# A change to a kernel

A Trainium2 kernel in raw Bass. Each change is traced through the code before it is run; then its result is given, and at the end why.

## The inputs

The reference program's inputs, by name, type and shape:

~~~text
x: float32 [8, 512, 1024]
ctx_512: float32 [8, 512, 256]
L0_ffn_select_weight: float32 [8, 1024, 8]
L0_ffn_select_mean_diff: float32 [8, 1024]
L0_ffn_imp_center: float32 [8]
L0_ffn_imp_slope: float32 [8]
L0_ffn_lora_update: float32 [8, 1024, 8]
L0_ffn_lora_degen: float32 [8, 1024, 8]
L0_ffn_bias_w: float32 [8, 1024]
L0_ffn_debias_w: float32 [8, 1024]
~~~

## The kernel

This version passes the check below. Parts that the changes do not touch are left out, as marked.

~~~python
import concourse.bass as bass
from concourse import mybir
from contextlib import ExitStack
def xattn_ffn(nc: bass.Bass, x, ctx_in, sel_w, sel_mu, imp_center, imp_slope, lora_up, lora_dn,
              bias_w, debias_w, out):
    f32, f16 = mybir.dt.float32, mybir.dt.float16
    ALU = mybir.AluOpType
    ACT = mybir.ActivationFunctionType
    AX = mybir.AxisListType
    P = 128
    B, S, E = x.shape
    CE = ctx_in.shape[2]
    D = 32
    KV = CE // D
    G = E // D // KV
    ST = S // P
    CB = CE // P
    NX, _, NS = sel_w.shape
    EC = E // P
    UNITS = B * KV
    TILES = B * ST
    EPS = 1e-5
    UP = 16.0
    EXP_SCALE = 1.0 / (UP * UP * D ** 0.5)
    SHIFT_UNIT = 4096.0
    NP3 = 3 * D
    STACK = NP3 + 1
    NE = NX * NS
    WC = 2 * NE + NX
    ONE_ROW = 96
    assert NE + NX <= ONE_ROW and G * D == P and S == 512 and NE + NX <= P
    q_scr = nc.dram_tensor("q_split", [B, 2, KV, P, S], f16, kind="Internal").ap()
    k_scr = nc.dram_tensor("k_split", [B, 2, CB, P, S], f16, kind="Internal").ap()
    o_scr = nc.dram_tensor("x_attended", [B, S, G, KV, D], f32, kind="Internal").ap()
    def wait(eng, sem, count):
        if not isinstance(count, int) or count > 0:
            eng.wait_ge(sem, count)
    with ExitStack() as keep:
        sem = lambda name: keep.enter_context(nc.semaphore(name))
        ident = keep.enter_context(nc.sbuf_tensor("ident", [P, P], f32))
        ones = keep.enter_context(nc.sbuf_tensor("ones", [P, P], f32))
        power = keep.enter_context(nc.sbuf_tensor("power", [P, 1], f32))
        consts_set, ident_set = sem("consts_set"), sem("ident_set")
        SLOTS = 4
        q_stack = keep.enter_context(nc.sbuf_tensor("q_stack", [STACK, SLOTS, G, S], f16))
        k_stack = keep.enter_context(nc.sbuf_tensor("k_stack", [STACK, SLOTS, S], f16))
        high_mem = keep.enter_context(nc.sbuf_tensor("high_mem", [P, SLOTS * S], f32))
        highs = high_mem[:].bitcast(f16).rearrange("p (k l s) -> p k l s", k=2, l=SLOTS)
        q_high, k_high = highs[:, 0], highs[:, 1]
# ... lines 50 to 52 left out
        def load_unit(sp, u):
            b, h, slot = u // KV, u % KV, u % SLOTS
            c, rows = h * D // P, slice(h * D % P, h * D % P + D)
            high = k_scr[b, 0, c, rows]
            if u > 0:
                sp.dma_start(q_high[:, slot], q_scr[b, 0, h]).then_inc(m_in[slot], 16)
                sp.dma_start(k_high[:, slot], high.unsqueeze(0).to_broadcast([G, D, S])).then_inc(m_in[slot], 16)
            by_group = lambda part: q_scr[b, part, h].rearrange("(g d) s -> d g s", d=D)
            for row, part in enumerate((0, 0, 1)):
                sp.dma_start(q_stack[row * D:(row + 1) * D, slot], by_group(part)).then_inc(s_in[slot], 16)
            for row, part in enumerate((0, 1, 0)):
                sp.dma_start(k_stack[row * D:(row + 1) * D, slot], k_scr[b, part, c, rows]).then_inc(s_in[slot], 16)
        GROUPS, EARLY = 4, 2
        xa_early = [keep.enter_context(nc.sbuf_tensor(f"xa{i}", [P, ST, E], f32)) for i in range(EARLY)]
        t_in = [sem(f"t_in{i}") for i in range(GROUPS * ST)]
        a_tiles = o_scr.rearrange("b (t p) g h d -> (b t) p (g h d)", p=P)
        kb = lambda name, shape: keep.enter_context(nc.sbuf_tensor(name, shape, f32))
        sel_sb = kb("sel_sb", [P, NX, EC, NS])
        upd_sb = kb("upd_sb", [P, NX, EC, NS])
        deg_sb = kb("deg_sb", [P, NX, EC, NS])
        deg_cols = kb("deg_cols", [P, EC, NE])
        mu_sb = kb("mu_sb", [P, NX, EC])
        deb_sb = kb("deb_sb", [P, NX, EC])
# ... lines 76 to 83 left out
        w_in, b_in, zeroed, prep, folded = sem("w_in"), sem("b_in"), sem("zeroed"), sem("prep"), sem("folded")
        down_turned, down_copied, cst_done = sem("down_turned"), sem("down_copied"), sem("cst_done")
        with ExitStack() as own:
            sb = lambda name, shape, dt: own.enter_context(nc.sbuf_tensor(name, shape, dt))
            BANKS, SUMS = 3, 3
            row_max = sb("row_max", [P, 2, G * ST], f32)
# ... lines 90 to 96 left out
            HALF = KV // 2
# ... lines 98 to 101 left out
            Q_PART, K_PART, PRODUCTS = KV * 2 * P, CB * 2 * P, 3 * NX * NS * EC
# ... lines 103 to 106 left out
            k_main = sb("k_parts", [P, 2, CB, 2 * P], f16)
            q_early = first_use[:, 0:Q_PART].bitcast(f16).rearrange("p (l h s) -> p l h s", l=2, h=KV)
            k_early = first_use[:, Q_PART:Q_PART + K_PART].bitcast(f16).rearrange("p (l c s) -> p l c s", l=2, c=CB)
            UPFRONT = 2 + ST
            x_tile = lambda n: xa_early[0][:, n - 2] if 2 <= n < UPFRONT else xin[:, n % 2]
            c_tile = lambda n: cin_early[:, n - 2] if 2 <= n < UPFRONT else cin[:, n % 2]
            q_parts_of = lambda n: q_early if n // 2 == 1 else q_main
            k_parts_of = lambda n: k_early if n // 2 == 1 else k_main
            stats = sb("stats", [P, 2, 2, 6], f32)
            mv = sb("mv", [P, 2, 2], f32)
# ... lines 117 to 119 left out
            psum = own.enter_context(nc.psum_tensor("psum", [P, 8, S], f32))
            s_ps, st_ps, o_ps = psum[:, 0:G], psum[:, G:G + BANKS], psum[:, G + BANKS]
            tail_mem = probs[:].rearrange("p s t g c -> p s (t g c)")
            as_tiles = lambda v: v.rearrange("p (t e) -> p t e", e=E)
            xa = xa_early + [as_tiles(tail_mem[:, s, 0:ST * E]) for s in range(2)]
            x_out = as_tiles(tail_mem[:, 1, ST * E:2 * ST * E])
# ... lines 126 to 133 left out
            z_sb = sb("z_sb", [P, ST, WC], f32)
            sq = sel_sb[:].rearrange("p n c s -> p (n c s)")[:, 0:ST * NE].rearrange("p (t m) -> p t m", t=ST)
            rows = upd_sb[:].rearrange("p n c s -> p (n c s)")[:, 0:12 * ST * NX].rearrange(
                "p (j t n) -> p j t n", j=12, t=ST)
            y_sq = sb("y_sq", [P, 2, ST], f32)
            top = sb("top", [P, 2, ST], f32)
            z_e = sb("z_e", [P, ST, NX], f32)
            x_scale = sb("x_scale", [P, GROUPS, ST], f32)
            skip_part = sb("skip_part", [P, ST], f32)
            shift_in = [sem("shift_in0"), sem("shift_in1")]
            v_sem = [sem("v_in0"), sem("v_in1")]
            a_out = [sem("a_out0"), sem("a_out1")]
            xo_in, o_scaled = [sem("xo_in0"), sem("xo_in1")], sem("o_scaled")
            max_scored, reduced, max_turned = sem("max_scored"), sem("reduced"), sem("max_turned")
            shift_made, scored, exped, pv_done = sem("shift_made"), sem("scored"), sem("exped"), sem("pv_done")
            front_done, back_done, den_done = sem("front_done"), sem("back_done"), sem("den_done")
            x_in = [sem("x_in0"), sem("x_in1")]
            x_first = [sem(f"x_first{i}") for i in range(UPFRONT)]
            first_in, early_out = sem("first_in"), sem("early_out")
            stats_done, mv_done, var_ready = sem("stats_done"), sem("mv_done"), sem("var_ready")
            rstd_done, xn_done = sem("rstd_done"), sem("xn_done")
            centred = sem("centred")
            turned, high_done, low_done = sem("turned"), sem("high_done"), sem("low_done")
            split_out = sem("split_out")
            o_taken, den_taken, inv_made, o_made = sem("o_taken"), sem("den_taken"), sem("inv_made"), sem("o_made")
            t_out = [sem(f"t_out{i}") for i in range(ST)]
            ln_chain, gate_chain = sem("ln_chain"), sem("gate_chain")
            var_ready3, rstd_done3, y_done = sem("var_ready3"), sem("rstd_done3"), sem("y_done")
            y_turned, yT_done, z_done = sem("y_turned"), sem("yT_done"), sem("z_done")
            z_read, e_ready, e_done, mix_done = sem("z_read"), sem("e_ready"), sem("e_done"), sem("mix_done")
            mix_turned, mixT_done, r_done, final = sem("mix_turned"), sem("mixT_done"), sem("r_done"), sem("final")
            block = own.enter_context(nc.Block())
            NSC = ST * G
            AHEAD = 2
            LEAD = ST + ST // 2
            live = lambda u: 0 <= u < UNITS
            stored = lambda pairs: 32 * (pairs - 1) if pairs > 1 else 32 * pairs
            maxima_at = lambda u, t: ((u * ST + t + LEAD) // ST, (t + LEAD) % ST)
            FIRST, PIECES = ST + 1, 3
            tile_of = lambda u: (u + AHEAD) // 2 + FIRST
            whole = lambda n: FIRST <= n < TILES
            BEGIN = ((0, 4, 9, 13, NSC), (0, 4, 8, 12, NSC))
            MIDST = ((2, 6, 11, 15), (2, 6, 10, 14))
            CENTRE_AT = (13, NSC)
            DOWN_AT, FOLD_AT = ((-AHEAD, ST - 1), (1 - AHEAD, 0)), (1 - AHEAD, ST - 1)
            filled = [("part", n, i) for n in range(FIRST) for i in range(PIECES)]
            for u in range(-AHEAD, UNITS + 2):
                for t in range(ST):
                    scores = [("score", u, n) for n in range(BEGIN[u % 2][t], BEGIN[u % 2][t + 1])] if live(u) else []
                    half = MIDST[u % 2][t] - BEGIN[u % 2][t]
                    if u % 2 == 1 and t < PIECES and whole(tile_of(u)):
                        filled.append(("part", tile_of(u), t))
                    filled += scores[:half]
                    if t == 2 and live(u + 1):
                        filled.append(("max", u + 1, 0))
                    filled += scores[half:]
                    if t == (ST - 1 if u % 2 == 1 else 2) and live(u - 1):
                        filled.append(("den", u - 1, 0))
            KEPT = {"score": 2, "max": 2, "den": (5, 5), "part": 6}
# ... lines 193 to 202 left out
            spare = [i for i in range(BANKS) if i != bank_of["den", UNITS - 1, 0]]
            y_ps = s_ps.rearrange("p (t c) s -> p t (c s)", t=2).rearrange("p t (c m) -> p t c m", m=P)
            z_ps = st_ps[:, spare[0]].rearrange("p (t w) -> p t w", t=2)
            mix_ps = st_ps[:, 1 - spare[0]].rearrange("p (t m) -> p t m", t=ST)
            pair = lambda first: psum[:, first:first + 2].rearrange("p a s -> p (a s)")
            r_ps = pair(G + BANKS - 1)
            LAST_R = 6
            SPREAD = {ST * B - LAST_R + i: (r_ps, pair(0), pair(2))[i % 3] for i in range(LAST_R)}
            result_bank = lambda n: SPREAD.get(n, r_ps)
            previous = lambda n: n - 3 if n - 3 in SPREAD else n - 1
            def x_landed(eng, n):
                if n < UPFRONT:
                    eng.wait_ge(x_first[n], 32)
                else:
                    eng.wait_ge(x_in[n % 2], 32 * ((n - UPFRONT) // 2 + 1))
            def steps(eng, body):
                for q in range(B + 1):
                    body(q, q % GROUPS, q < B, q > 0)
            o_tiles = out.rearrange("b (t p) e -> (b t) p e", p=P)
            @block.gpsimd
            def _(pool):
# ... lines 224 to 227 left out
                pool.affine_select(out=ident[:], in_=ident[:], compare_op=ALU.not_equal, fill=1.0,
                                   base=0, pattern=[[-1, P]], channel_multiplier=1
                                   ).then_inc(consts_set, 1)
                def inverse_root(n):
                    k = n % 2
                    wait(pool, var_ready, n + 1)
                    wait(pool, xn_done, n - 1)
                    pool.tensor_tensor(rstd[:, k:k + 1], var_eps[:, k:k + 1], power[:], ALU.pow
                                       ).then_inc(rstd_done, 1)
                pool.wait_ge(consts_set, 3)
                pool.memset(k_stack[NP3:STACK], SHIFT_UNIT).then_inc(rows_set, 1)
                pool.wait_ge(rows_set, 1)
                for n in range(3):
                    inverse_root(n)
                pool.memset(c_part[:], 0.0).then_inc(zeroed, 1)
                pool.memset(down[:], 0.0).then_inc(zeroed, 1)
                pool.memset(mix[:], 0.0).then_inc(zeroed, 1)
                for n in range(NX):
                    pool.memset(rank[:, n:n + 1], float(NX - n)).then_inc(zeroed, 1)
                pool.wait_ge(zeroed, 3 + NX)
                pool.memset(down[ONE_ROW:ONE_ROW + 1, :], 1.0).then_inc(zeroed, 1)
                pool.wait_ge(zeroed, 4 + NX)
                for n in range(3, FIRST):
                    inverse_root(n)
                pool.wait_ge(w_in, 80)
                for n, w in enumerate((sel_sb, upd_sb)):
                    pool.tensor_copy(w_all[:, :, n * NE:(n + 1) * NE].rearrange("p c (n s) -> p c n s", n=NX),
                                     w[:].rearrange("p n c s -> p c n s"))
                pool.tensor_copy(deg_cols[:].rearrange("p c (n s) -> p c n s", n=NX),
                                 deg_sb[:].rearrange("p n c s -> p c n s"))
                pool.tensor_scalar(w_all[:, :, 2 * NE:], mu_sb[:].rearrange("p n c -> p c n"), -2.0, None,
                                   ALU.mult).then_inc(prep, 1)
                inverse_root(FIRST)
                for n, (w, m) in enumerate(((sel_sb, mu_sb), (upd_sb, deb_sb))):
                    pool.tensor_tensor(prod[:, n], w[:].rearrange("p n c s -> p n s c"),
                                       m[:].unsqueeze(2).to_broadcast([P, NX, NS, EC]), ALU.mult)
                pool.tensor_scalar(prod[:, 2, :, 1, :], mu_sb[:], -1.0, None, ALU.mult).then_inc(prep, 1)
                pool.wait_ge(prep, 2)
                pool.tensor_tensor(prod[:, 2, :, 0, :], prod[:, 2, :, 1, :], mu_sb[:], ALU.mult).then_inc(prep, 1)
                pool.wait_ge(prep, 3)
                both, mean = prod[:, 0:2].rearrange("p k n s c -> p (k n s) c"), prod[:, 2, :, 0, :]
                for i, width in enumerate((4, 2, 1)):
                    for terms, total in ((both, c_part[:, 0:2 * NE]), (mean, c_part[:, 2 * NE:WC])):
                        sum_to = total.unsqueeze(2) if width == 1 else terms[:, :, 0:width]
                        last = pool.tensor_tensor(sum_to, terms[:, :, 0:width], terms[:, :, width:2 * width], ALU.add)
                    last.then_inc(prep, 1)
                    pool.wait_ge(prep, 4 + i)
                def normalise(u):
                    half, h = u // HALF % 2, u % HALF
                    wait(pool, inv_made, u + 1)
                    wait(pool, o_taken, u + 1)
                    turned_rows = o_t[:, u % 2].rearrange("p (a d) -> p a d", d=D)
                    pool.tensor_tensor(turned_rows, turned_rows,
                                       inv[:, u % 2].unsqueeze(2).to_broadcast([P, S // D, D]),
                                       ALU.mult).then_inc(o_scaled, 1)
                    wait(pool, xo_in[half], 16 * G * HALF * (u // KV + 1))
                    wait(pool, o_scaled, u + 1)
                    pool.tensor_tensor(o_all[:, half, :, h, :], o_all[:, half, :, h, :], turned_rows,
                                       ALU.add).then_inc(o_made, 1)
                def row_root(q, k, t):
                    n = ST * q + t
                    wait(pool, ln_chain, 2 * n + 2)
                    pool.tensor_scalar(var_eps3[:, t:t + 1], mv3[:, k, t, 1:2], EPS, None, ALU.add
                                       ).then_inc(var_ready3, 1)
                    wait(pool, var_ready3, n + 1)
                    pool.tensor_tensor(rstd3[:, k, t:t + 1], var_eps3[:, t:t + 1], power[:],
                                       ALU.pow).then_inc(rstd_done3, 1)
                    wait(pool, rstd_done3, 2 * n + 1)
                    pool.tensor_scalar(neg_mr[:, k, t:t + 1], mv3[:, k, t, 0:1], rstd3[:, k, t:t + 1], -1.0,
                                       ALU.mult, ALU.mult).then_inc(rstd_done3, 1)
                for u in range(-AHEAD, UNITS + 2):
# ... lines 299 to 307 left out
                    if u % 2 == 1 and whole(tile_of(u) + 1):
                        inverse_root(tile_of(u) + 1)
                    if u == UNITS - 1:
                        for t in range(ST):
# ... lines 312 to 320 left out
            def _(sp):
                def load_x(n):
                    b, t = n // ST, n % ST
                    last_use = n - UPFRONT if n < UPFRONT + 2 else n - 2
                    landed = x_first[n] if n < UPFRONT else x_in[n % 2]
                    if n >= UPFRONT:
                        sp.wait_ge(centred, last_use + 1)
                        sp.wait_ge(turned, PIECES * last_use + 1)
                    sp.dma_start(x_tile(n), x[b, t * P:(t + 1) * P, :]).then_inc(landed, 16)
                    sp.dma_start(c_tile(n), ctx_in[b, t * P:(t + 1) * P, :]).then_inc(landed, 16)
                def load_first_highs(pair):
                    last = 2 * pair + 1
                    cols = slice(2 * pair * P, 2 * (pair + 1) * P)
                    sp.wait_ge(high_done, PIECES * last + 2)
                    sp.dma_start(q_high[:, 0, cols], q_parts_of(last)[:, 0, 0, :]).then_inc(first_in, 16)
                    for g in range(G):
                        sp.dma_start(k_high[g * D:(g + 1) * D, 0, cols], k_parts_of(last)[0:D, 0, 0, :]
                                     ).then_inc(first_in, 16)
                def store_split(n):
                    b, cols = n // ST, slice((n - 1) % ST * P, (n % ST + 1) * P)
                    landed = early_out if n // 2 == 1 else split_out
                    wait(sp, low_done, PIECES * (n + 1))
                    sp.dma_start(q_scr[b, :, :, :, cols].rearrange("l h p s -> p (l h) s"),
                                 q_parts_of(n)[:].rearrange("p l h s -> p (l h) s")).then_inc(landed, 16)
                    sp.dma_start(k_scr[b, :, :, :, cols].rearrange("l h p s -> p (l h) s"),
                                 k_parts_of(n)[:].rearrange("p l h s -> p (l h) s")).then_inc(landed, 16)
                def send_shift(u):
                    wait(sp, shift_made, u + 1)
                    sp.dma_start(q_stack[NP3:STACK, u % SLOTS].rearrange("r g s -> r (g s)"),
                                 shift[:, u % 2, :]).then_inc(shift_in[u % 2], 16)
                def load_v(u):
                    wait(sp, pv_done, ST * (u - 1))
                    sp.dma_start(v_in[:, u % 2], ctx_in[u // KV, :, u % KV * D:(u % KV + 1) * D]
                                 .rearrange("(t p) d -> p t d", p=P)).then_inc(v_sem[u % 2], 16)
                def store_half(u):
                    b, half = u // KV, u // HALF % 2
                    wait(sp, o_made, u + 1)
                    for g in range(G):
                        sp.dma_start(o_scr[b, :, g, half * HALF:(half + 1) * HALF, :]
                                     .rearrange("(a c) h d -> c a (h d)", c=D),
                                     o_all[g * D:(g + 1) * D, half].rearrange("c a h d -> c a (h d)")
                                     ).then_inc(a_out[half], 16)
                def load_addend(j, g):
                    b, half = j // 2, j % 2
                    wait(sp, a_out[half], 64 * b)
                    for h in range(HALF):
                        cols = slice(((half * HALF + h) * G + g) * D, ((half * HALF + h) * G + g + 1) * D)
                        sp.dma_start(o_all[g * D:(g + 1) * D, half, :, h, :],
                                     x[b, :, cols].rearrange("(a c) d -> c a d", c=D)).then_inc(xo_in[half], 16)
                for n in range(FIRST):
                    load_x(n)
                for dst, src in ((sel_sb, sel_w), (upd_sb, lora_up), (deg_sb, lora_dn)):
                    sp.dma_start(dst[:].rearrange("p n c s -> p n (c s)"),
                                 src.rearrange("n (p c) s -> p n (c s)", c=EC)).then_inc(w_in, 16)
                sp.dma_start(mu_sb[:], sel_mu.rearrange("n (p c) -> p n c", c=EC)).then_inc(w_in, 16)
                sp.dma_start(deb_sb[:], debias_w.rearrange("n (p c) -> p n c", c=EC)).then_inc(w_in, 16)
                load_first_highs(0)
                store_split(1)
                load_x(FIRST)
                sp.wait_ge(zeroed, 3)
                sp.dma_start(down[NE:NE + NX, :], bias_w).then_inc(b_in, 16)
                sp.dma_start(c_part[0:1, WC:WC + NX], imp_center.rearrange("(o n) -> o n", o=1)).then_inc(b_in, 16)
                sp.dma_start(c_part[0:1, WC + NX:], imp_slope.rearrange("(o n) -> o n", o=1)).then_inc(b_in, 16)
                load_first_highs(1)
                store_split(3)
                load_x(FIRST + 1)
                sp.wait_ge(split_out, 32)
                sp.wait_ge(early_out, 32)
                load_unit(sp, 0)
                load_unit(sp, 1)
                load_v(0)
                load_unit(sp, 2)
                send_shift(0)
                load_x(FIRST + 2)
                load_unit(sp, 3)
                for u in range(-AHEAD, UNITS + 2):
                    n = tile_of(u)
                    if u % 2 == 0 and (n - 1) % 2 == 1 and FIRST <= n - 1 < TILES:
                        store_split(n - 1)
                    if SLOTS <= u + 3 < UNITS:
                        wait(sp, scored, NSC * u)
                        if (u + 3) % KV == 0:
                            sp.wait_ge(split_out, stored(2 * ((u + 3) // KV + 1)))
                        load_unit(sp, u + 3)
                    if live(u) and live(u + 1):
                        load_v(u + 1)
                        send_shift(u + 1)
                    if live(u - 3) and (u - 3) % HALF == HALF - 1:
                        store_half(u - 3)
# ... lines 410 to 412 left out
                    if live(u) and u % 2 == 0 and n + 2 < TILES:
                        load_x(n + 2)
                    if u == UNITS - KV:
                        sp.wait_ge(prep, 6)
                        for half in range(2):
                            sp.wait_ge(a_out[half], 64 * EARLY)
                        sp.wait_ge(low_done, PIECES * TILES)
                    if UNITS - KV <= u < UNITS:
                        n = u - (UNITS - KV)
                        sp.dma_start(xa_early[n // ST][:, n % ST, :], a_tiles[n]).then_inc(t_in[n], 16)
                sp.wait_ge(b_in, 48)
                def load(q, k, t):
                    n = ST * q + t
                    wait(sp, final, n - GROUPS * ST + 1)
                    for half in range(2):
                        sp.wait_ge(a_out[half], 64 * (q + 1))
                    sp.dma_start(xa[k][:, t, :], a_tiles[n]).then_inc(t_in[ST * k + t], 16)
                def store(q, t):
                    n = ST * q + t
                    sp.wait_ge(final, n + 1)
                    sp.dma_start(o_tiles[n],
                                 x_out[:, t, :]).then_inc(t_out[t], 16)
                def body(q, k, more, before):
                    for t in range(ST):
                        if before:
                            store(q - 1, t)
                        if EARLY < q + GROUPS - 1 < B:
                            load(q + GROUPS - 1, (k + GROUPS - 1) % GROUPS, t)
                for u in (UNITS - 2, UNITS - 1):
                    sp.wait_ge(pv_done, ST * (u + 1))
                    sp.wait_ge(back_done, u + 1)
                    if u == UNITS - 2:
                        for t in range(ST):
                            load(EARLY, EARLY, t)
                store_half(UNITS - 1)
                steps(sp, body)
                for t in range(ST):
                    sp.wait_ge(t_out[t], 16 * B)
            @block.tensor
            def _(pe):
                def score_rows(u, t):
                    if u == 0 and t == 0:
                        pe.wait_ge(first_in, 16 * 2 * (G + 1))
                    elif t == 0:
                        pe.wait_ge(m_in[u % SLOTS], 16 * 2 * (u // SLOTS + (u % SLOTS > 0)))
                    wait(pe, reduced, ST * u + t)
                    for g in range(G):
                        rows = slice(g * D, (g + 1) * D)
                        last = pe.matmul(s_ps[:, g, :], q_high[rows, u % SLOTS, t * P:(t + 1) * P],
                                         k_high[rows, u % SLOTS, :], start=True, stop=True)
                    last.then_inc(max_scored, 1)
                def bank_free(*use):
                    what, u, n = bank_before.get(use, ("nothing", 0, 0))
                    if what == "score":
                        pe.wait_ge(exped, NSC * u + n + 1)
                    if what == "max":
                        pe.wait_ge(shift_made, u + 1)
                    if what == "den":
                        pe.wait_ge(den_taken, u + 1)
                    if what == "part":
                        pe.wait_ge(low_done, PIECES * u + n + 1)
                def turn_part(n, i):
                    if i == 0:
                        x_landed(pe, n)
                    else:
                        wait(pe, xn_done, n + 1)
                    bank_free("part", n, i)
                    bank = st_ps[:, bank_of["part", n, i], :]
                    for c in range(CB if i == 0 else KV // 2):
                        src = c_tile(n) if i == 0 else xn[:, n % 2, (i - 1) * E // 2:i * E // 2]
                        last = pe.transpose(bank[:, c * P:(c + 1) * P], src[:, c * P:(c + 1) * P], ident[:])
                    last.then_inc(turned, 1)
                def score_keys(u, begin, end):
                    if begin == 0:
                        wait(pe, s_in[u % SLOTS], 96 * (u // SLOTS + 1))
                        wait(pe, shift_in[u % 2], 16 * (u // 2 + 1))
                    for n in range(begin, end):
                        t, g = n // G, n % G
                        bank_free("score", u, n)
                        for row in range(0, P, D):
                            last = pe.matmul(st_ps[row:row + D, bank_of["score", u, n], :],
                                             k_stack[:, u % SLOTS, t * P + row:t * P + row + D],
                                             q_stack[:, u % SLOTS, g, :], start=True, stop=True)
                        last.then_inc(scored, 1)
                def gather(u, t):
                    if u == 0 and t == 0:
                        pe.wait_ge(cst_done, 1)
                    if t == 0:
                        wait(pe, v_sem[u % 2], 16 * (u // 2 + 1))
                        wait(pe, o_taken, u)
                    wait(pe, exped, NSC * u + G * (t + 1))
                    for g in range(G):
                        last = pe.matmul(o_ps[g * D:(g + 1) * D, :], v_in[:, u % 2, t, :],
                                         probs[:, u % 2, t, g, :], start=(t == 0), stop=(t == ST - 1))
                    last.then_inc(pv_done, 1)
                def first_denominators(u):
                    wait(pe, front_done, u + 1)
                    bank_free("den", u, 0)
                    wait(pe, den_taken, u)
                    for g in range(G):
                        pe.matmul(st_ps[g * D:(g + 1) * D, bank_of["den", u, 0], :], ones[:, 0:D],
                                  sums[:, 2 * u % SUMS, g, :], start=True, stop=False)
                def last_denominators(u):
                    wait(pe, back_done, u + 1)
                    for g in range(G):
                        last = pe.matmul(st_ps[g * D:(g + 1) * D, bank_of["den", u, 0], :], ones[:, 0:D],
                                         sums[:, (2 * u + 1) % SUMS, g, :], start=False, stop=True)
                    last.then_inc(den_done, 1)
                def turn_max(u):
                    wait(pe, reduced, ST * (u + 1))
                    bank_free("max", u, 0)
                    pe.transpose(st_ps[0:G * ST, bank_of["max", u, 0], 0:P], row_max[:, u % 2, :], ident[:]).then_inc(max_turned, 1)
                def turn_down(half):
                    pe.wait_ge(prep, 1)
                    wait(pe, down_copied, half)
                    for i in range(4):
                        last = pe.transpose(o_ps[0:NE, i * P:(i + 1) * P], deg_cols[:, 4 * half + i, :], ident[:])
                    last.then_inc(down_turned, 1)
                def fold_constants():
                    pe.wait_ge(prep, 6)
                    pe.wait_ge(b_in, 48)
                    pe.wait_ge(down_copied, 2)
                    pe.matmul(o_ps[:, 0:WC + 2 * NX], ones[:], c_part[:], start=True, stop=True
                              ).then_inc(folded, 1)
                pe.wait_ge(consts_set, 3)
                for n in range(FIRST):
                    for i in range(PIECES):
                        turn_part(n, i)
                pe.wait_ge(rows_set, 1)
                for u in range(-AHEAD, UNITS + 2):
                    for t in range(ST):
                        if live(maxima_at(u, t)[0]):
                            score_rows(*maxima_at(u, t))
                        if t == ST - 1 and live(u - 1) and live(u) and u % 2 == 0:
                            last_denominators(u - 1)
                        if t == 0 and live(u - 2) and u % 2 == 0:
                            last_denominators(u - 2)
                        if u % 2 == 1 and t < PIECES and whole(tile_of(u)):
                            turn_part(tile_of(u), t)
                        if (u, t) in DOWN_AT:
                            turn_down(DOWN_AT.index((u, t)))
                        if (u, t) == FOLD_AT:
                            fold_constants()
                        if live(u):
                            score_keys(u, BEGIN[u % 2][t], MIDST[u % 2][t])
                        if t == 0:
                            if live(u - 1):
                                gather(u - 1, ST - 1)
                        elif live(u):
                            gather(u, t - 1)
                        if t == 2 and live(u + 1):
                            turn_max(u + 1)
                        if live(u):
                            score_keys(u, MIDST[u % 2][t], BEGIN[u % 2][t + 1])
                        if t == (ST - 1 if u % 2 == 1 else 2) and live(u - 1) and live(u):
                            first_denominators(u - 1)
                def turn(q, t):
                    n = ST * q + t
                    if n == 0:
                        pe.wait_ge(reduced, ST * UNITS)
                    wait(pe, y_done, n + 1)
                    wait(pe, yT_done, n - 1)
                    for c in range(EC):
                        last = pe.transpose(y_ps[:, t % 2, c, :], y[:, t % 2, c:E:EC], ident[:])
                    last.then_inc(y_turned, 1)
                def project(q, t):
                    n = ST * q + t
                    if n == 0:
                        pe.wait_ge(exped, NSC * UNITS)
                        pe.wait_ge(den_taken, UNITS - 1)
                    wait(pe, yT_done, n + 1)
                    if t % 2 == 0:
                        wait(pe, z_read, ST // 2 * q + t // 2)
                    for c in range(EC):
                        last = pe.matmul(z_ps[:, t % 2, 0:WC], yT[:, t % 2, c, :], w_all[:, c, :],
                                         start=(c == 0), stop=(c == EC - 1))
                    last.then_inc(z_done, 1)
                def turn_mix(q):
                    if q == 0:
                        pe.wait_ge(den_taken, UNITS)
                        pe.wait_ge(o_taken, UNITS)
                    wait(pe, mix_done, q + 1)
                    wait(pe, mixT_done, q)
                    for t in range(ST):
                        last = pe.transpose(mix_ps[:, t, :], mix[:, t, :], ident[:])
                    last.then_inc(mix_turned, 1)
                def result(q, t):
                    n = ST * q + t
                    wait(pe, mixT_done, q + 1)
                    if n - 1 in SPREAD and n - 3 not in SPREAD:
                        wait(pe, yT_done, ST * B + n - (ST * B - LAST_R) - 2)
                    else:
                        wait(pe, final, previous(n) + 1)
                    for half in range(2):
                        last = pe.matmul(result_bank(n)[:, half * 512:(half + 1) * 512], mixT[:, t, :],
                                         down[:, half * 512:(half + 1) * 512], start=True, stop=True)
                    last.then_inc(r_done, 1)
# ... lines 610 to 645 left out
            def _(act):
                def copy_down(half):
                    act.wait_ge(down_turned, half + 1)
                    act.activation(down[0:NE, :].rearrange("m (p c) -> m c p", c=EC)[:, 4 * half:4 * half + 4, :],
                                   o_ps[0:NE].rearrange("m (c p) -> m c p", p=P), ACT.Copy
                                   ).then_inc(down_copied, 1)
                def copy_constants():
                    act.wait_ge(folded, 1)
                    act.activation(cst[:], o_ps[:, 0:WC + 2 * NX], ACT.Copy).then_inc(cst_done, 1)
                    act.wait_ge(cst_done, 1)
                    act.activation(neg_slope[:], cst[:, WC + NX:], ACT.Copy, scale=-1.0).then_inc(cst_done, 1)
                def make_shift(u):
                    wait(act, max_turned, u + 1)
                    wait(act, shift_in[u % 2], 16 * (u // 2))
                    act.activation(shift[:, u % 2, :], st_ps[0:G * ST, bank_of["max", u, 0], 0:P], ACT.Copy,
                                   scale=-1.0 / SHIFT_UNIT).then_inc(shift_made, 1)
                def centre(n):
                    wait(act, var_ready, n + 1)
                    wait(act, turned, PIECES * (n - 1))
                    act.activation(xn[:, n % 2], x_tile(n), ACT.Identity, scale=1.0,
                                   bias=neg_mean[:, n % 2:n % 2 + 1]).then_inc(centred, 1)
                def scale_centred(n):
                    act.wait_ge(centred, n + 1)
                    wait(act, rstd_done, n + 1)
                    act.activation(xn[:, n % 2], xn[:, n % 2], ACT.Copy, scale=rstd[:, n % 2:n % 2 + 1]
                                   ).then_inc(xn_done, 1)
                def high_part(n, i):
                    cols = slice(n % 2 * P, (n % 2 + 1) * P)
                    wait(act, turned, PIECES * n + i + 1)
                    if n % 2 == 0 and i == 0 and n >= ST:
                        act.wait_ge(split_out, stored(n // 2))
# ... lines 677 to 697 left out
                def normalise(q, k, t):
                    n = ST * q + t
                    if n == 0:
                        act.wait_ge(split_out, stored(2 * B))
                    wait(act, rstd_done3, 2 * n + 2)
                    wait(act, y_turned, n - 1)
                    act.activation(y[:, t % 2, :].rearrange("p (h g d) -> p h g d", h=KV, g=G),
                                   xa[k][:, t, :].rearrange("p (g h d) -> p h g d", h=KV, g=G),
                                   ACT.Identity, scale=rstd3[:, k, t:t + 1], bias=neg_mr[:, k, t:t + 1]).then_inc(y_done, 1)
                for u in range(-AHEAD, UNITS):
                    tile = tile_of(u)
                    def centring_pass():
                        if u % 2 == 0 and whole(tile):
                            scale_centred(tile)
                        if u % 2 == 1 and whole(tile + 1):
                            centre(tile + 1)
                    for t in range(ST):
# ... lines 715 to 722 left out
                        if live(u):
                            s = u % 2
                            for n in range(BEGIN[u % 2][t], BEGIN[u % 2][t + 1]):
                                keys, g = n // G, n % G
                                if g == 0:
                                    wait(act, pv_done, ST * (u - 2) + keys + 1)
                                    wait(act, front_done if keys < ST // 2 else back_done, u - 1)
                                if n == MIDST[u % 2][2] and live(u + 1):
                                    make_shift(u + 1)
# ... lines 732 to 742 left out
                def copy_yT(q, t):
                    n = ST * q + t
                    if n == 0:
                        act.wait_ge(max_scored, ST * UNITS)
                    wait(act, y_turned, n + 1)
                    wait(act, z_done, n - 1)
                    act.activation(yT[:, t % 2], y_ps[:, t % 2], ACT.Copy).then_inc(yT_done, 1)
                def body(q, k, more, before):
# ... lines 751 to 771 left out
                        copy_yT(q + 1, 0)
                        normalise(q + 1, after, 2)
                    if more:
                        wait(act, e_ready, q + 1)
                        act.activation(z_e[:], rows[:, 7], ACT.Exp).then_inc(e_done, 1)
                    if following:
                        copy_yT(q + 1, 1)
                        normalise(q + 1, after, 3)
                        copy_yT(q + 1, 2)
                steps(act, body)
            @block.vector
            def _(dve):
                def largest(u, t):
                    if t == 0:
                        wait(dve, max_turned, u - 1)
                    wait(dve, max_scored, ST * u + t + 1)
                    dve.reduce_max(row_max[:, u % 2, t:G * ST:ST], s_ps[:], AX.X).then_inc(reduced, 1)
                def take_rows(u):
                    wait(dve, pv_done, ST * (u + 1))
                    wait(dve, o_made, u - 1)
                    dve.transpose(o_t[:, u % 2, :], o_ps[:]).then_inc(o_taken, 1)
                def take_denominators(u):
                    wait(dve, den_done, u + 1)
                    wait(dve, inv_made, u)
                    dve.transpose(den_t[:], st_ps[:, bank_of["den", u, 0], :]).then_inc(den_taken, 1)
                def invert(u):
                    wait(dve, den_taken, u + 1)
                    wait(dve, o_made, u - 1)
                    dve.reciprocal(inv[:, u % 2, :], den_t[:, 0:S:D]).then_inc(inv_made, 1)
                def moments(n):
                    first_moments(n)
                    last_moments(n)
                def first_moments(n):
                    x_landed(dve, n)
                    dve.bn_stats(stats[:, n % 2, 0, :], x_tile(n)[:, 0:512])
                def last_moments(n):
                    dve.bn_stats(stats[:, n % 2, 1, :], x_tile(n)[:, 512:1024]).then_inc(stats_done, 1)
                def variance(n):
                    dve.wait_ge(stats_done, n + 1)
                    wait(dve, xn_done, n - 1)
                    dve.bn_aggr(mv[:, n % 2], stats[:, n % 2]).then_inc(mv_done, 1)
                def guard(n):
                    k = n % 2
                    dve.wait_ge(mv_done, n + 1)
                    dve.tensor_scalar(neg_mean[:, k:k + 1], mv[:, k, 0:1], -1.0, None, ALU.mult)
                    dve.tensor_scalar_add(var_eps[:, k:k + 1], mv[:, k, 1:2], EPS).then_inc(var_ready, 1)
                def low_part(n, i):
                    cols = slice(n % 2 * P, (n % 2 + 1) * P)
                    dve.wait_ge(high_done, PIECES * n + i + 1)
                    bank = st_ps[:, bank_of["part", n, i], :]
                    if i == 0:
                        dve.scalar_tensor_tensor(out=k_parts_of(n)[:, 1, :, cols],
                                                 in0=bank[:, 0:CE].rearrange("p (c s) -> p c s", s=P), scalar=UP,
                                                 in1=k_parts_of(n)[:, 0, :, cols], op0=ALU.mult, op1=ALU.subtract
                                                 ).then_inc(low_done, 1)
                    else:
                        heads = slice(4 * i - 4, 4 * i)
                        dve.scalar_tensor_tensor(out=q_parts_of(n)[:, 1, heads, cols],
                                                 in0=bank.rearrange("p (c s) -> p c s", s=P), scalar=UP,
                                                 in1=q_parts_of(n)[:, 0, heads, cols], op0=ALU.mult, op1=ALU.subtract
                                                 ).then_inc(low_done, 1)
                def statistics(n):
                    moments(n)
                    variance(n)
                    guard(n)
                statistics(0)
                for n in range(FIRST):
                    statistics(n + 1)
                    for i in range(PIECES):
                        low_part(n, i)
                LN = 2
                ARGS, GATE = 7, 15
                def row_moments(q, k, t):
                    n, s = ST * q + t, t % 2
                    wait(dve, t_in[ST * k + t], 16 * (q // GROUPS + 1))
                    dve.bn_stats(stats3[:, s, 0, :], xa[k][:, t, 0:512])
                    dve.bn_stats(stats3[:, s, 1, :], xa[k][:, t, 512:1024]).then_inc(ln_chain, 1)
                    dve.wait_ge(ln_chain, LN * n + 1)
                    dve.bn_aggr(mv3[:, k, t, :], stats3[:, s]).then_inc(ln_chain, 1)
                for u in range(-AHEAD, UNITS + 1):
                    n = tile_of(u)
                    early, late = live(u) and u % 2 == 0 and whole(n + 1), u % 2 == 1 and whole(n)
                    for t in range(ST):
                        if u == 1 - AHEAD and t == 2:
                            statistics(FIRST + 1)
                        if live(maxima_at(u, t)[0]):
                            largest(*maxima_at(u, t))
                        if late and t < PIECES:
                            low_part(n, t)
                        if t == 0 and live(u - 2) and u % 2 == 0:
                            take_denominators(u - 2)
                        if t == 0 and live(u - 1):
                            take_rows(u - 1)
                        if t == 1 and live(u - 2):
                            invert(u - 2)
                        if early and t == 0 and u == 0:
                            first_moments(n + 1)
                        if early and t == 1:
# ... lines 870 to 877 left out
                        if u * ST + t in range(ST * UNITS - 6, ST * UNITS - 2):
                            row_moments(0, 0, u * ST + t - (ST * UNITS - 6))
                def read_z(q, pair):
                    n = ST * q + 2 * pair
                    wait(dve, mix_done, q)
                    wait(dve, z_done, n + 2)
                    dve.tensor_tensor(z_sb[:, 2 * pair:2 * pair + 2, :], z_ps[:, :, 0:WC],
                                      cst[:, 0:WC].unsqueeze(1).to_broadcast([P, 2, WC]), ALU.subtract
                                      ).then_inc(z_read, 1)
                row = lambda j: rows[:, j]
                over = lambda v: v.unsqueeze(1).to_broadcast([P, ST, NX])
                each = lambda v: v.unsqueeze(2).to_broadcast([P, ST, NX])
                def linker(q, done):
                    count = [done]
                    def link(ins):
                        count[0] += 1
                        ins.then_inc(gate_chain, 1)
                        dve.wait_ge(gate_chain, GATE * q + count[0])
                    return link, count
# ... lines 897 to 982 left out
_INS = ['x', 'ctx_512', 'L0_ffn_select_weight', 'L0_ffn_select_mean_diff', 'L0_ffn_imp_center',
        'L0_ffn_imp_slope', 'L0_ffn_lora_update', 'L0_ffn_lora_degen', 'L0_ffn_bias_w',
        'L0_ffn_debias_w']
def kernel(**inputs):
# ... lines 987 to 992 left out
    for name in _INS:
        a = _np.ascontiguousarray(inputs[name])
        arrays[f"in_{name}_dram"] = a
        args.append(nc.dram_tensor(f"in_{name}_dram", a.shape, _mybir.dt.from_np(a.dtype), kind="ExternalInput").ap())
    args.append(nc.dram_tensor("out_0_dram", inputs['x'].shape, _mybir.dt.float32, kind="ExternalOutput").ap())
# ... lines 998 to 1001 left out
~~~

## The check

Each version is built for the chip and then run in the instruction-level simulator with its race detector on. The run must end, and the outputs must be finite and agree with the reference within bounds. A version can fail by a data race, a semaphore race, a deadlock, NaN or inf, wrong values, a read of memory that it has not written, or a refusal by the build. The simulator fills memory that was never written with NaN and refuses most reads of bytes that still belong to an earlier tile.

## Change 1, to the kernel above

~~~diff
--- before.py
+++ after.py
@@ -150,6 +150,7 @@
             x_in = [sem("x_in0"), sem("x_in1")]
             x_first = [sem(f"x_first{i}") for i in range(UPFRONT)]
             first_in, early_out = sem("first_in"), sem("early_out")
+            half_scored, half_reduced = sem("half_scored"), sem("half_reduced")
             stats_done, mv_done, var_ready = sem("stats_done"), sem("mv_done"), sem("var_ready")
             rstd_done, xn_done = sem("rstd_done"), sem("xn_done")
             centred = sem("centred")
@@ -239,6 +240,13 @@
                 pool.wait_ge(rows_set, 1)
                 for n in range(3):
                     inverse_root(n)
+                by_rows = lambda w: w.rearrange("n (p c) s -> p n (c s)", c=EC)
+                pool.dma_start(sel_sb[:].rearrange("p n c s -> p n (c s)"), by_rows(sel_w)).then_inc(w_in, 16)
+                pool.dma_start(upd_sb[:].rearrange("p n c s -> p n (c s)"), by_rows(lora_up)).then_inc(w_in, 16)
+                pool.dma_start(deg_sb[:].rearrange("p n c s -> p n (c s)"), by_rows(lora_dn)).then_inc(w_in, 16)
+                inverse_root(3)
+                pool.dma_start(mu_sb[:], sel_mu.rearrange("n (p c) -> p n c", c=EC)).then_inc(w_in, 16)
+                pool.dma_start(deb_sb[:], debias_w.rearrange("n (p c) -> p n c", c=EC)).then_inc(w_in, 16)
                 pool.memset(c_part[:], 0.0).then_inc(zeroed, 1)
                 pool.memset(down[:], 0.0).then_inc(zeroed, 1)
                 pool.memset(mix[:], 0.0).then_inc(zeroed, 1)
@@ -247,7 +255,7 @@
                 pool.wait_ge(zeroed, 3 + NX)
                 pool.memset(down[ONE_ROW:ONE_ROW + 1, :], 1.0).then_inc(zeroed, 1)
                 pool.wait_ge(zeroed, 4 + NX)
-                for n in range(3, FIRST):
+                for n in range(ST, FIRST):
                     inverse_root(n)
                 pool.wait_ge(w_in, 80)
                 for n, w in enumerate((sel_sb, upd_sb)):
@@ -332,8 +340,9 @@
                     last = 2 * pair + 1
                     cols = slice(2 * pair * P, 2 * (pair + 1) * P)
                     sp.wait_ge(high_done, PIECES * last + 2)
-                    sp.dma_start(q_high[:, 0, cols], q_parts_of(last)[:, 0, 0, :]).then_inc(first_in, 16)
-                    for g in range(G):
+                    if pair == 0:
+                        sp.dma_start(q_high[:, 0, cols], q_main[:, 0, 0, :]).then_inc(first_in, 16)
+                    for g in range(pair, G):
                         sp.dma_start(k_high[g * D:(g + 1) * D, 0, cols], k_parts_of(last)[0:D, 0, 0, :]
                                      ).then_inc(first_in, 16)
                 def store_split(n):
@@ -367,16 +376,10 @@
                         cols = slice(((half * HALF + h) * G + g) * D, ((half * HALF + h) * G + g + 1) * D)
                         sp.dma_start(o_all[g * D:(g + 1) * D, half, :, h, :],
                                      x[b, :, cols].rearrange("(a c) d -> c a d", c=D)).then_inc(xo_in[half], 16)
-                for n in range(FIRST):
+                for n in range(FIRST + 1):
                     load_x(n)
-                for dst, src in ((sel_sb, sel_w), (upd_sb, lora_up), (deg_sb, lora_dn)):
-                    sp.dma_start(dst[:].rearrange("p n c s -> p n (c s)"),
-                                 src.rearrange("n (p c) s -> p n (c s)", c=EC)).then_inc(w_in, 16)
-                sp.dma_start(mu_sb[:], sel_mu.rearrange("n (p c) -> p n c", c=EC)).then_inc(w_in, 16)
-                sp.dma_start(deb_sb[:], debias_w.rearrange("n (p c) -> p n c", c=EC)).then_inc(w_in, 16)
+                store_split(1)
                 load_first_highs(0)
-                store_split(1)
-                load_x(FIRST)
                 sp.wait_ge(zeroed, 3)
                 sp.dma_start(down[NE:NE + NX, :], bias_w).then_inc(b_in, 16)
                 sp.dma_start(c_part[0:1, WC:WC + NX], imp_center.rearrange("(o n) -> o n", o=1)).then_inc(b_in, 16)
@@ -388,9 +391,9 @@
                 sp.wait_ge(early_out, 32)
                 load_unit(sp, 0)
                 load_unit(sp, 1)
+                send_shift(0)
                 load_v(0)
                 load_unit(sp, 2)
-                send_shift(0)
                 load_x(FIRST + 2)
                 load_unit(sp, 3)
                 for u in range(-AHEAD, UNITS + 2):
@@ -450,10 +453,24 @@
                     sp.wait_ge(t_out[t], 16 * B)
             @block.tensor
             def _(pe):
+                def first_rows(t):
+                    if t == 0:
+                        pe.wait_ge(first_in, 16 * 2 * G)
+                    for half in range(2):
+                        wait(pe, reduced if half else half_reduced, t)
+                        for g in range(2 * half, 2 * half + 2):
+                            rows = slice(g * D, (g + 1) * D)
+                            keys = k_high[rows, 0, :]
+                            queries = (q_high[rows, 0, t * P:(t + 1) * P] if t < ST // 2 else
+                                       q_early[rows, 0, 0, (t - ST // 2) * P:(t - ST // 2 + 1) * P])
+                            if g == 0:
+                                pe.matmul(s_ps[:, 0, 0:2 * P], queries, keys[:, 0:2 * P], start=True, stop=True)
+                                pe.matmul(s_ps[:, 0, 2 * P:S], queries, k_early[rows, 0, 0, :], start=True, stop=True)
+                            else:
+                                last = pe.matmul(s_ps[:, g, :], queries, keys, start=True, stop=True)
+                        last.then_inc(max_scored if half else half_scored, 1)
                 def score_rows(u, t):
-                    if u == 0 and t == 0:
-                        pe.wait_ge(first_in, 16 * 2 * (G + 1))
-                    elif t == 0:
+                    if t == 0:
                         pe.wait_ge(m_in[u % SLOTS], 16 * 2 * (u // SLOTS + (u % SLOTS > 0)))
                     wait(pe, reduced, ST * u + t)
                     for g in range(G):
@@ -541,7 +558,9 @@
                 pe.wait_ge(rows_set, 1)
                 for u in range(-AHEAD, UNITS + 2):
                     for t in range(ST):
-                        if live(maxima_at(u, t)[0]):
+                        if maxima_at(u, t)[0] == 0:
+                            first_rows(maxima_at(u, t)[1])
+                        elif live(maxima_at(u, t)[0]):
                             score_rows(*maxima_at(u, t))
                         if t == ST - 1 and live(u - 1) and live(u) and u % 2 == 0:
                             last_denominators(u - 1)
@@ -781,6 +800,12 @@
                 steps(act, body)
             @block.vector
             def _(dve):
+                def first_largest(t):
+                    for half in range(2):
+                        wait(dve, max_scored if half else half_scored, t + 1)
+                        dve.reduce_max(row_max[:, 0, 2 * half * ST + t:2 * (half + 1) * ST:ST],
+                                       s_ps[:, 2 * half:2 * half + 2], AX.X
+                                       ).then_inc(reduced if half else half_reduced, 1)
                 def largest(u, t):
                     if t == 0:
                         wait(dve, max_turned, u - 1)
@@ -834,10 +859,13 @@
                     moments(n)
                     variance(n)
                     guard(n)
-                statistics(0)
+                for n in range(2):
+                    statistics(n)
                 for n in range(FIRST):
-                    statistics(n + 1)
-                    for i in range(PIECES):
+                    low_part(n, 0)
+                    if n + 2 <= FIRST:
+                        statistics(n + 2)
+                    for i in range(1, PIECES):
                         low_part(n, i)
                 LN = 2
                 ARGS, GATE = 7, 15
@@ -854,7 +882,9 @@
                     for t in range(ST):
                         if u == 1 - AHEAD and t == 2:
                             statistics(FIRST + 1)
-                        if live(maxima_at(u, t)[0]):
+                        if maxima_at(u, t)[0] == 0:
+                            first_largest(maxima_at(u, t)[1])
+                        elif live(maxima_at(u, t)[0]):
                             largest(*maxima_at(u, t))
                         if late and t < PIECES:
                             low_part(n, t)
~~~

### Trace

1. The hunks, in order.
- Two semaphores are added: `half_scored`, `half_reduced`.
- Pool issues the five `w_in` DMAs into `sel_sb`, `upd_sb`, `deg_sb`, `mu_sb`, `deb_sb`, with `inverse_root(3)` among them. The later range becomes `range(ST, FIRST)`.
- `load_first_highs`: q is copied only for pair 0, and pair 1 copies k only for g = 1..3.
- SP prologue: `load_x(5)` moves up front, the weight DMAs leave, and `store_split(1)` moves before `load_first_highs(0)`.
- `send_shift(0)` moves before `load_v(0)`.
- PE: `first_rows` replaces `score_rows(0, t)` and reads `q_early` and `k_early`.
- DVE: `first_largest` is added, and the statistics are interleaved one tile further ahead.

2. Weights. Five increments of 16 meet `pool.wait_ge(w_in, 80)`, which is the full total. No printed line uses those tiles before that wait. The DMAs are plain f32 copies, legal on Pool, and their sources are inputs. Closed.

3. inverse_root order. The calls are 0, 1, 2, 3, then `range(4, 5)` = 4, then 5, so each n appears once. The zeroing memsets now follow `inverse_root(3)`, which needs var_ready 4 and xn_done 2. SP waits `zeroed` 3 only after tile loads 0..5 and the pair 0 transfers, and tile 3's statistics need nothing SP issues after that wait. No cycle.

4. DVE prologue. The order is stats 0, 1; low(0,0); stats 2; low(0,1), low(0,2); low(1,0); stats 3; and so on. At n = 3: low(3,0), stats 5. At n = 4, 6 <= 5 is false. Stats 0..5 are each done once, and `statistics(FIRST + 1)` = 6 still follows. `variance(n+2)` waits xn_done n+1, so tile n must be scaled. This needs rstd n and `centre(n)`'s turned 3(n-1), meaning tile n-2 fully turned, whose banks need only low parts already issued. ACT's prologue body is left out, so its exact order is not visible. `var_eps` and `neg_mean` slot n%2 is rewritten only after xn_done n+1. No deadlock appears.

5. first_in count. Pair 0 gives 1 + 4 = 5 DMAs, pair 1 gives 3, total 8 = 128. PE waits `16 * 2 * G` = 128. This agrees and is the full sum, so no mixed increments can meet it early.

6. Operands of `first_rows`. t = 0, 1 read `q_high` columns 0:256, loaded by pair 0. t = 2, 3 read `q_early[rows, 0, 0, 0:128]` and `[128:256]`, tiles 2 and 3. For g = 0, keys 0:256 come from `k_high` and 256:512 from `k_early[0:32, 0, 0, :]`. For g = 1..3, `k_high` 256:512 comes from pair 1. Are the direct reads of the early tiles ordered? Pair 1 is issued after `high_done` 3*3+2 = 11, which covers part 1 of tile 3 (head 0), and PE waits for the completion. Both f16 operands start at the same partition g*32. The two start=True matmuls into bank 0 use disjoint columns and one row tile; the Trainium skill's PSUM page says the flag clears bits and not data, so the first half survives. Closed.

7. Half handshake. For t = 0: PE g 0, 1 raises half_scored 1; DVE reduces banks 0:2 into row_max columns 0, 4; g 2, 3 raises max_scored 1 and DVE writes columns 8, 12. At t = 1 PE waits half_reduced 1 before banks 0, 1 and reduced 1 before banks 2, 3. At t = 3 the last columns are 3, 7, 11, 15. `reduced` ends at 4, as unit 1 and `turn_max(0)` expect. Each reduce reads [128, 2, 512] and writes [128, 2].

8. Later reuse of `first_use`. Its definition is left out. If it lies under `probs`, exps of unit 0 come after `scored`, which PE raises after all `first_rows`. Other aliases cannot be checked from the printed lines.

9. `send_shift(0)` waits shift_made 1, thus reduced 4 and turn_max at (u, t) = (-1, 2). Before that PE runs unit 1 rows t = 0, needing m_in[1], issued by `load_unit(sp, 1)` beforehand. Unit 2 rows begin at (0, 2), later. No cycle.

10. The swap of `store_split(1)` and `load_first_highs(0)`. Pair 0 has last = 1, so `k_parts_of(1)` is `k_main` and q is `q_main`. Who overwrites these next? Tile 4: 4 // 2 = 2, so `high_part(4, i)` writes `k_main` and `q_main`, columns 0:128 of part 0. Its printed guard is `act.wait_ge(split_out, stored(n // 2))` with stored(2) = 32, exactly the two DMAs of `store_split(1)`.

11. Before the change, the five reading DMAs were issued ahead of those two stores on the same SP queue. The Trainium skill's DMA page says that, within one queue of one engine, a later descriptor's completion shows that an earlier one has finished reading. With 32- and 128-partition transfers using all 16 engines, split_out 32 could stand for the highs having been read. After the change the stores are issued first. split_out reaches 32 with the five later DMAs perhaps not read yet, and nothing in that count covers them.

12. Does another path order them? `high_part(4, 0)` also waits turned 13; PE's `turn_part(4, 0)` waits x_first[4] and a bank freed by low_done. x_first[4] was issued before everything in question. rstd 4 depends on Pool and DVE, neither of which waits on `first_in`. PE's wait for 128 comes only after its FIRST prologue. `load_x(5)` gives no edge. So the DMA read of `k_main[0:32, 0, 0, 0:128]` and of `q_main[:, 0, 0, 0:128]` is unordered against ACT's write for tile 4.

13. Could an omitted line of `high_part` wait on `first_in`? That part is left out. A wait for 80 could be met by a mixture with pair 1's increments, since SP issues pair 1 without awaiting pair 0; a wait for the old total 160 would never be met now. The diff changes no ACT line, so such a guard is unlikely.

14. Weighing. Counts, slices, operands and the deadlock search close. The swap in step 10 takes away the cover of split_out over the reads of the main part tiles, and the printed lines offer no replacement. Values would probably still be right in timing, but a detector that follows ordering should report ACT's tile 4 write against the SP transfers. The forecast is a data race; the residual doubt is the hidden part of `high_part`.

Verdict before the run: it fails with a data race (chance of passing: 24 in 100).

### Result

The version failed with a data race.

~~~text
RaceCondition: Single-core race (core 0)
WRITE(k_parts) without proper synchronization with prior op READ(k_parts) that updates first_in to 80, but this WRITE only waited on first_in >= 0. The prior op is SDMA packets on HWDGE queue of SP (qSPDynamicHW) engines 0,1,2,3,4,5,6,7,8,9,10,11,12,13,14,15 (#18 on engine 0).
Prior Instruction I-1174 :  SP DMACopy out=[dt.float16@high_mem_set+395264:[[4096, 32], [1, 256]]] in=[dt.float16@k_parts_set:[[1024, 32], [1, 256]]] queue=qSPDynamicHW mode=Copy oob_is_err=True cce_op=AluOpType.bypass single_packet=False ant_dge_precooked=False  update:S[first_in]+=16
Current Instruction I-13076 : ACT Activation wait:S[split_out]>=32 out=[dt.float16@k_parts_set:[[1024, 128], [256, 2], [1, 128]]] in=[dt.float32@psum_set+2048:[[4096, 128], [1, 256]], 0, 16, 0] func=ActivationFunctionType.Copy  update:S[high_done]++1
~~~

## Trying a fix

Steps 10 to 12 found this fault. READ(k_parts), which raises first_in to 80, is pair 0's last key copy; the ACT write waiting on split_out>=32 is tile 4's high_part. Issuing load_first_highs(0) before store_split(1) restores the cover.

~~~diff
--- before.py
+++ after.py
@@ -379,6 +379,6 @@
                 for n in range(FIRST + 1):
                     load_x(n)
+                load_first_highs(0)
                 store_split(1)
-                load_first_highs(0)
                 sp.wait_ge(zeroed, 3)
                 sp.dma_start(down[NE:NE + NX, :], bias_w).then_inc(b_in, 16)
~~~

The five pair 0 reads again precede the stores in SP's rings, so split_out 32 covers them, for q_main as for k_main. No count changes, and high_done 5 is available before low_done 6. The remaining risk is the new PE read of q_early and k_early: the left-out layout of first_use may put it under a later write. If `first_use` lies under `probs`, step 8's order through `scored` likely guards that, which favours a pass. Chance of passing: 82 in 100.

The patched version passed the check.

The pass confirms that issuing `load_first_highs(0)` first removes the reported race; the patched version was not run on a chip. The patch cures the fault and adds no wait. It gives up only the earlier issue of `store_split(1)`; the rest of the change stays. Pair 1 already loads before `store_split(3)`, so no second place shows. The forecast's remark on `first_use` rests on left-out lines, and no run tested it alone.

## Why change 1 failed

The deciding rule comes from the Trainium skill's DMA page: within one queue of one engine, a later descriptor's completion shows that an earlier one has finished reading, not the reverse. Before the change, the copies stood ahead of the stores on SP's queue, so ACT's wait for the stores also covered those reads.

On a chip. Nothing printed holds ACT back until the copies have read, so unit 0's maxima could use tile 4's keys. Not run.

The trace in hindsight. The forecast of a data race was right, by the right cause. Step 11 decided it: "split_out reaches 32 with the five later DMAs perhaps not read yet". Step 10 supplied the guard, and step 12 looked for other paths and found none. Step 13 guessed about left-out lines of `high_part`; the message settles it with "only waited on first_in >= 0". Steps 4 and 8 also leaned on left-out lines (ACT's prologue, `first_use`). The patched version passes with the change's lines there intact, which settles them for the simulator only. The trace named no second fault, and the run of the patched version showed none.

To carry over. When DMAs on one queue are swapped, find each wait on the completion of one that also stood for the reads of another issued before it; after the swap that count no longer covers those reads.
